# A change to a kernel

A Trainium2 kernel in Tile for eight cores. Each change is traced through the code before it is run; then its result is given, and at the end why.

## The reference

~~~python
import numpy as np
import jax
import jax.numpy as jnp
def _softmax(x, axis=-1):
    return jax.nn.softmax(x, axis=axis)
def _gelu(x):
    return jax.nn.gelu(x, approximate=True)
def _silu(x):
    return jax.nn.silu(x)
def _sigmoid(x):
    return jax.nn.sigmoid(x)
def _layernorm(x, axis=-1, eps=1e-5):
    m = jnp.mean(x, axis=axis, keepdims=True)
    v = jnp.var(x, axis=axis, keepdims=True)
    return (x - m) / jnp.sqrt(v + eps)
def _scatter_add(tgt, idx, src, axis=0):
    return tgt.at[idx].add(src)
def _segment_sum(src, seg, n):
    return jax.ops.segment_sum(src, seg, n)
kernel_name = 'mk_conv_preact_d1_conv_nhwc256_5d8b51'
def setup_float32(seed: int = 0):
    np.random.seed(seed)
    _w = jnp.asarray
    def _rec_inputs():
        import jax
        import jax.numpy as jnp
        _gk = jax.random.key(0)
        x = -0.0003929 + 0.9999 * jax.random.normal(jax.random.fold_in(_gk, 1), (2, 128, 256, 256), jnp.float32)
        return x
    x = _rec_inputs()
    def _L0_conv_setup():
        import jax, jax.numpy as jnp
        import numpy as np
        NUM_HEADS = 4
        key = jax.random.key(0)
        ks = jax.random.split(key, 5)
        B, T, F, C = (2, 128, 256, 256)
        s = 1.0 / np.sqrt(C)
        return {'x': jax.random.normal(ks[0], (B, T, F, C), jnp.float32), 'w_in': jax.random.normal(ks[1], (3 * C, C), jnp.float32) * s, 'b_in': jax.random.normal(ks[2], (3 * C,), jnp.float32) * 0.01, 'w_out': jax.random.normal(ks[3], (C, C), jnp.float32) * s, 'b_out': jax.random.normal(ks[4], (C,), jnp.float32) * 0.01, 'band': 16}
    _L0_conv_all = _L0_conv_setup()
    _L0_conv_in = {k: v for k, v in _L0_conv_all.items() if k in ('w_in', 'b_in', 'w_out', 'b_out', )}
    del _L0_conv_all
    return {
        "x": x,
        "L0_conv_w_in": _L0_conv_in["w_in"],
        "L0_conv_b_in": _L0_conv_in["b_in"],
        "L0_conv_w_out": _L0_conv_in["w_out"],
        "L0_conv_b_out": _L0_conv_in["b_out"],
    }
def reference_float32(x, L0_conv_w_in, L0_conv_b_in, L0_conv_w_out, L0_conv_b_out):
    import jax
    import jax.numpy as jnp
    def _L0_conv_ref(x, w_in, b_in, w_out, b_out, band):
        import jax, jax.numpy as jnp
        import numpy as np
        NUM_HEADS = 4
        B, T, F, C = x.shape
        H = NUM_HEADS
        D = C // H
        x2 = x.reshape(B * T, F, C)
        qkv = x2 @ w_in.T + b_in
        q, k, v = jnp.split(qkv, 3, axis=-1)
        def heads(t):
            return t.reshape(B * T, F, H, D).transpose(0, 2, 1, 3)
        q, k, v = (heads(q), heads(k), heads(v))
        scores = jnp.einsum('bhid,bhjd->bhij', q, k) / jnp.sqrt(jnp.asarray(D, x.dtype))
        i = jnp.arange(F)[:, None]
        j = jnp.arange(F)[None, :]
        keep = jnp.abs(i - j) <= band
        scores = jnp.where(keep, scores, -jnp.inf)
        attn = jax.nn.softmax(scores, axis=-1)
        out = jnp.einsum('bhij,bhjd->bhid', attn, v)
        out = out.transpose(0, 2, 1, 3).reshape(B * T, F, C)
        y = out @ w_out.T + b_out
        return y.reshape(B, T, F, C)
    def _gn(v, G=32, eps=1e-5):
        B_, H_, W_, C_ = v.shape
        g = v.reshape(B_, H_, W_, G, C_ // G)
        m = jnp.mean(g, axis=(1, 2, 4), keepdims=True)
        s = jnp.var(g, axis=(1, 2, 4), keepdims=True)
        return ((g - m) / jnp.sqrt(s + eps)).reshape(v.shape)
    def _ln_c(v, eps=1e-6):
        m = jnp.mean(v, axis=-1, keepdims=True)
        s = jnp.var(v, axis=-1, keepdims=True)
        return (v - m) / jnp.sqrt(s + eps)
    def _ln_t(v, eps=1e-5):
        m = jnp.mean(v, axis=-1, keepdims=True)
        s = jnp.var(v, axis=-1, keepdims=True)
        return (v - m) / jnp.sqrt(s + eps)
    def _to_tokens(v):
        B_, H_, W_, C_ = v.shape
        return v.reshape(B_, H_ * W_, C_)
    def _from_tokens(t, like):
        return t.reshape(like.shape)
    x = x + _L0_conv_ref(_gn(x), L0_conv_w_in, L0_conv_b_in, L0_conv_w_out, L0_conv_b_out, 16)
    return x
_drawn_inputs = setup_float32
def setup_float32(seed=0):
    import zlib
    import numpy as np
    out = dict(_drawn_inputs(seed))
    spreads = {}
    factors = {'L0_conv_b_in': 4.876, 'L0_conv_b_out': 6.043}
    for name, (base, spread) in spreads.items():
        noise = np.random.default_rng([zlib.crc32(name.encode()), seed]).standard_normal(out[name].shape)
        drawn = base * np.exp(spread * noise) if base else spread * noise
        out[name] = jnp.asarray(drawn.astype(out[name].dtype))
    for name, factor in factors.items():
        out[name] = (out[name] * factor).astype(out[name].dtype)
    return out
def setup_inputs():
    return {k: jnp.asarray(v).astype(jnp.bfloat16) for k, v in setup_float32(0).items()}
def reference(**inputs):
    out = reference_float32(**{k: v.astype(jnp.float32) for k, v in inputs.items()})
    return jax.tree.map(lambda v: v.astype(jnp.bfloat16), out)
~~~

## The kernel

This version passes the check below.

~~~python
from contextlib import ExitStack
import ml_dtypes
import numpy as np
from concourse import bass, mybir
from concourse.libnrt import get_dma_mask_from_physical, logical_to_physical_core_id
BF = mybir.dt.bfloat16
F32 = mybir.dt.float32
I32 = mybir.dt.int32
ALU = mybir.AluOpType
ACTF = mybir.ActivationFunctionType
AX = mybir.AxisListType
ENG = mybir.EngineType
GROUPS = [list(range(8))]
NP = 16
D = 6
I0 = [max(0, 64 * jb - 16) for jb in range(4)]
I1 = [min(256, 64 * jb + 80) for jb in range(4)]
OFF = [0, 80, 176, 272]
W = 352
F = 10
PEXP = 71
REXP = 67
LN2 = 0.6931471805599453
VS = 2.0 ** -69
WS = 2.0 ** -69
UPV = 2.0 ** 69
def input_shard_spec():
    return {"x": ("core_a", ("core_b", "hbm"), None, None)}
def _caps():
    i = np.arange(256)
    keep = np.abs(i[:, None] - i[None, :]) <= 16
    cap = np.where(keep, 3e38, -3e38).astype(np.float32)
    return np.concatenate([cap[0:128], cap[128:256]], axis=1)
def _consts():
    ident = np.eye(128, dtype=np.float32)
    mask = np.zeros((128, W), dtype=np.float32)
    for jb in range(4):
        j = 64 * jb + np.arange(64)[:, None]
        i = np.arange(I0[jb], I1[jb])[None, :]
        m = (np.abs(i - j) <= 16).astype(np.float32)
        mask[0:64, OFF[jb]:OFF[jb] + m.shape[1]] = m
        mask[64:128, OFF[jb]:OFF[jb] + m.shape[1]] = m
    cb = np.concatenate([ident, mask], axis=1).astype(ml_dtypes.bfloat16)
    g = np.arange(128) // 8
    blk = (g[:, None] == g[None, :]).astype(np.float32) / (8.0 * 128 * 256)
    sel = np.zeros((8, 128, 8), dtype=np.float32)
    for r in range(8):
        for s in range(8):
            sel[r, :, s] = 1.0 if r // 4 == s // 4 else 0.0
    return cb, blk.astype(np.float32), sel.reshape(8, 128 * 8)
def kernel(tc, ins, outs):
    nc = tc.nc
    x, w_in, b_in = ins["x"], ins["L0_conv_w_in"], ins["L0_conv_b_in"]
    w_out, b_out = ins["L0_conv_w_out"], ins["L0_conv_b_out"]
    out = outs[0]
    xf = x.rearrange("a t f c -> (a t f) c")
    of = out.rearrange("b t f c -> (b t f) c")
    cb_np, cf_np, sel_np = _consts()
    cb_d = nc.inline_tensor(cb_np, name="cb")
    cf_d = nc.inline_tensor(cf_np, name="cf")
    sel_d = nc.inline_tensor(sel_np, name="selt")
    cap_d = nc.inline_tensor(_caps(), name="caps")
    pid = nc.sync.partition_id()
    pid_act = nc.scalar.partition_id()
    with ExitStack() as st:
        per = st.enter_context(tc.sbuf_pool(name="per", bufs=1))
        land = st.enter_context(tc.sbuf_pool(name="land", bufs=D))
        wk = st.enter_context(tc.sbuf_pool(name="wk", bufs=2))
        wk3 = st.enter_context(tc.sbuf_pool(name="wk3", bufs=3))
        ps = st.enter_context(tc.psum_pool(name="ps", bufs=1))
        ring = [0]
        def bank(name="bank"):
            at = ring[0]
            ring[0] = (at + 1) % 6
            return ps.tile([128, 512], F32, name=f"{name}{ring.append(0) or len(ring)}", offset=2048 * at)
        def banks(name="banks"):
            ring[0] += ring[0] % 2
            at = ring[0] % 6
            ring[0] = (at + 2) % 6
            return ps.tile([128, 2, 512], F32, name=f"{name}{ring.append(0) or len(ring)}", offset=2048 * at)
        def single(i, name="one"):
            return ps.tile([128, 512], F32, name=f"{name}{ring.append(0) or len(ring)}", offset=2048 * i)
        def high_banks(name):
            return ps.tile([128, 2, 512], F32, name=f"{name}{ring.append(0) or len(ring)}", offset=2048 * 6)
        cb = per.tile([128, 128 + W], BF, name="cbs")
        nc.scalar.dma_start(out=cb[:], in_=cb_d[:])
        ident, mask = cb[:, 0:128], cb[:, 128:128 + W]
        identp = ident.rearrange("p (r b j) -> p b r j", r=2, b=4)
        xr = [per.tile([128, 4, 256], BF, name=f"x{p}") for p in range(NP)]
        win = per.tile([128, 6, 256], BF, name="win")
        won = per.tile([128, 2, 256], BF, name="won")
        for p in range(NP):
            nc.sync.dma_start(out=xr[p][:], in_=xf[p * 512:(p + 1) * 512, :].rearrange("(p k) c -> p k c", k=4))
        nc.sync.dma_start(out=win[:], in_=w_in.rearrange("(b p) c -> p b c", p=128))
        nc.sync.dma_start(out=won[:], in_=w_out.rearrange("(b p) c -> p b c", p=128))
        blk = per.tile([128, 128], F32, name="blk")
        nc.scalar.dma_start(out=blk[:], in_=cf_d[:])
        sel = per.tile([128, 8], F32, name="sel")
        nc.scalar.dma_start(out=sel[:], in_=sel_d[bass.ds(pid_act, 1), :].rearrange("o (p r) -> (o p) r", p=128))
        bqk = per.tile([128, 6], BF, name="bqk")
        nc.gpsimd.dma_start(out=bqk[:], in_=b_in[:].rearrange("(b p) -> p b", p=128))
        bob = per.tile([128, 256], BF, name="bob")
        nc.scalar.dma_start(out=bob[:], in_=b_out[:].rearrange("(o c) -> o c", o=1).broadcast_to([128, 256]))
        ones = per.tile([128, 64], BF, name="ones")
        warm = per.tile([128, 512], BF, name="warm")
        nc.vector.memset(warm[:], 1.0)
        nc.vector.memset(ones[:], 2.0 ** -PEXP)
        one1 = per.tile([128, 1], BF, name="one1")
        nc.vector.memset(one1[:], 1.0)
        cbias = per.tile([128, 2], F32, name="cbias")
        nc.vector.memset(cbias[:, 0:1], PEXP * LN2)
        nc.vector.memset(cbias[:, 1:2], REXP * LN2)
        nc.scalar.preload_act_table_set("natural_log_exp_and_others")
        mhalf = per.tile([128, 2], F32, name="mhalf")
        nc.vector.memset(mhalf[:], -0.5)
        xT = [per.tile([128, 2, 512], BF, name=f"xT{p}") for p in range(NP)]
        winT = per.tile([128, 2, 768], BF, name="winT")
        woT = per.tile([128, 2, 256], BF, name="woT")
        gram = [single(6), single(7)]
        sums = per.tile([128, 2, 2, F + 1], F32, name="sums")
        nc.vector.memset(sums[:], 0.0)
        def squares_on_pe(p):
            return p >= F or p % 2 == 0
        def transpose_mm(p, h, t, stats=False):
            for k in range(4):
                xs = xr[p][:, k, h * 128:(h + 1) * 128]
                nc.tensor.matmul(t[:, k * 128:(k + 1) * 128], xs, identp, start=True, stop=True)
                if stats and squares_on_pe(p):
                    nc.tensor.matmul(gram[h][:, 0:128], xs, xs, start=(p == 0 and k == 0), stop=False, skip_group_check=True)
            return t
        def transpose_evac(p, h, t, act, stats=False):
            dst = xT[p][:, h, :].rearrange("c (q k) -> c k q", k=4)
            src = t[:].rearrange("c (k q) -> c k q", k=4)
            acc = sums[:, h, 0, p:p + 1] if stats else None
            if act:
                nc.scalar.activation(out=dst, in_=src, func=ACTF.Identity, accum_out=acc)
            elif stats:
                nc.vector.tensor_scalar(out=dst, in0=src, scalar1=1.0, scalar2=0.0, op0=ALU.mult, op1=ALU.add, accum_out=acc)
            else:
                nc.vector.tensor_copy(out=dst, in_=src)
        def squares(p, h, act):
            sq = wk.tile([128, 512], BF, name="sq")
            acc, row = sums[:, h, 1, p:p + 1], xT[p][:, h, :]
            if act:
                nc.scalar.activation(out=sq[:], in_=row, func=ACTF.Square, accum_out=acc)
            else:
                nc.vector.scalar_tensor_tensor(out=sq[:], in0=row, scalar=1.0, in1=row, op0=ALU.mult, op1=ALU.mult,
                                               accum_out=acc)
        def transpose(p, stats, act=(True, True)):
            for h in range(2):
                transpose_evac(p, h, transpose_mm(p, h, bank(), stats), act[h], stats)
            if stats and not squares_on_pe(p):
                for h in range(2):
                    squares(p, h, act[h])
        def win_block(h, q):
            t = bank()
            for b in range(3):
                nc.tensor.matmul(t[:, b * 128:(b + 1) * 128], win[:, q * 3 + b, h * 128:(h + 1) * 128], ident, start=True, stop=True)
            return t
        def win_evac(t, h, q, act):
            dst = winT[:, h, q * 384:(q + 1) * 384]
            if act:
                nc.scalar.activation(out=dst, in_=t[:, 0:384], func=ACTF.Copy)
            else:
                nc.vector.tensor_copy(out=dst, in_=t[:, 0:384])
        def won_block():
            t = single(6)
            for h in range(2):
                for b in range(2):
                    nc.tensor.matmul(t[:, h * 256 + b * 128:h * 256 + (b + 1) * 128], won[:, b, h * 128:(h + 1) * 128], ident,
                                     start=True, stop=True)
            return t
        with tc.manual_schedule(engines={ENG.PE, ENG.DVE, ENG.Activation}):
            idle = single(7)
            for _ in range(7):
                nc.tensor.matmul(idle[:], warm[:, 0:128], warm[:], start=True, stop=True)
            for p in range(F):
                transpose(p, True, (True, False))
            for p in range(F, NP):
                for h in range(2):
                    for k in range(4):
                        xs = xr[p][:, k, h * 128:(h + 1) * 128]
                        last = p == NP - 1 and k == 3
                        nc.tensor.matmul(gram[h][:, 0:128], xs, xs, start=False, stop=last, skip_group_check=True)
                        nc.tensor.matmul(gram[h][:, 128:129], xs, one1[:], start=False, stop=last, skip_group_check=True)
            wt = [win_block(h, q) for h in range(2) for q in range(2)]
            win_evac(wt[0], 0, 0, True)
            win_evac(wt[1], 0, 1, True)
            transpose(F, False)
            transpose(F + 1, False)
            stat = per.tile([128, 2, 2], F32, name="stat")
            for h in range(2):
                nc.vector.tensor_copy(out=sums[:, h, 0, F:F + 1], in_=gram[h][:, 128:129])
                junk = wk.tile([128, 128], F32, name="junk")
                nc.vector.scalar_tensor_tensor(out=junk[:], in0=gram[h][:, 0:128], scalar=1.0, in1=ident, op0=ALU.mult,
                                               op1=ALU.mult, accum_out=sums[:, h, 1, F:F + 1])
            nc.vector.tensor_reduce(out=stat[:], in_=sums[:], axis=AX.X, op=ALU.add)
            win_evac(wt[2], 1, 0, False)
            win_evac(wt[3], 1, 1, False)
            every = per.tile([128, 8, 4], F32, name="every")
            with tc.collective(replica_groups=GROUPS, shared_outs=[every[:]], sems=1) as cc:
                (recv,) = cc.sems
                inc = cc.remote_dma_broadcast_einops(every[:], stat[:].rearrange("p h s -> p (h s)"), remote_sem=recv,
                                                     repeat="R p f -> S p R f")
                cc.wait_inc(recv, inc, acquire=[every[:]])
            ev2 = per.tile([128, 4, 8], F32, name="ev2")
            nc.vector.tensor_tensor(out=ev2[:], in0=every[:].rearrange("p r f -> p f r"),
                                    in1=sel[:].unsqueeze(1).broadcast_to([128, 4, 8]), op=ALU.mult)
            tot = per.tile([128, 4], F32, name="tot")
            nc.vector.tensor_reduce(out=tot[:], in_=ev2[:], axis=AX.X, op=ALU.add)
            gps = single(7)
            nc.tensor.matmul(gps[:, 0:4], blk[:], tot[:], start=True, stop=True)
            for p in range(F + 2, F + 3):
                transpose(p, False)
            tb = [transpose_mm(F + 3, h, bank()) for h in range(2)]
            transpose_evac(F + 3, 0, tb[0], True)
            wob = won_block()
            mv = gps[:, 0:4].rearrange("p (h s) -> p h s", h=2)
            var = per.tile([128, 2], F32, name="var")
            mean = per.tile([128, 2], F32, name="mean")
            nc.vector.tensor_copy(out=mean[:], in_=mv[:, :, 0])
            nc.vector.tensor_tensor(out=var[:], in0=mean[:], in1=mean[:], op=ALU.mult)
            nc.vector.scalar_tensor_tensor(out=var[:], in0=mv[:, :, 1], scalar=1e-5, in1=var[:], op0=ALU.add, op1=ALU.subtract)
            rstd = per.tile([128, 2], F32, name="rstd")
            nc.gpsimd.tensor_tensor(out=rstd[:], in0=var[:], in1=mhalf[:], op=ALU.pow)
            nm = per.tile([128, 2, 2], BF, name="nm")
            nc.vector.tensor_scalar(out=nm[:, :, 0], in0=mean[:], scalar1=-1.0, scalar2=None, op0=ALU.mult)
            nml = per.tile([128, 2], F32, name="nml")
            nc.vector.tensor_tensor(out=nml[:], in0=mean[:], in1=nm[:, :, 0], op=ALU.add)
            nc.vector.tensor_scalar(out=nm[:, :, 1], in0=nml[:], scalar1=-1.0, scalar2=None, op0=ALU.mult)
            ws = per.tile([128, 2, 512], BF, name="ws")
            wv = per.tile([128, 2, 256], BF, name="wv")
            for h in range(2):
                nc.vector.tensor_scalar(out=ws[:, h, 0:512], in0=winT[:, h, 0:512], scalar1=rstd[:, h:h + 1], scalar2=None,
                                        op0=ALU.mult)
            rstdv = per.tile([128, 2], F32, name="rstdv")
            nc.gpsimd.tensor_scalar(out=rstdv[:], in0=rstd[:], scalar1=VS, scalar2=None, op0=ALU.mult)
            for h in range(2):
                nc.scalar.activation(out=wv[:, h, :], in_=winT[:, h, 512:768], func=ACTF.Copy, scale=rstdv[:, h:h + 1])
            qkb = per.tile([128, 4], F32, name="qkb")
            def biases_mm(fbs):
                qps = single(7)
                for u, fb in enumerate(fbs):
                    for h in range(2):
                        wt_ = ws[:, h, fb * 128:(fb + 1) * 128] if fb < 4 else wv[:, h, (fb - 4) * 128:(fb - 3) * 128]
                        nc.tensor.matmul(qps[:, u * 2:u * 2 + 2], wt_, nm[:, h, :],
                                         start=(h == 0), stop=(h == 1))
                return qps
            def biases_add(qps, fbs, at):
                o = qkb[:, at:at + 2]
                nc.vector.tensor_reduce(out=o, in_=qps[:, 0:4].rearrange("p (b s) -> p b s", s=2), axis=AX.X, op=ALU.add)
                nc.vector.scalar_tensor_tensor(out=o, in0=o, scalar=UPV if at else 1.0, in1=bqk[:, fbs[0]:fbs[0] + 2],
                                               op0=ALU.mult, op1=ALU.add)
            biases_add(biases_mm((0, 1)), (0, 1), 0)
        bo = per.tile([128, 256], BF, name="bo")
        bv = per.tile([128, 2, 2], BF, name="bv")
        bvx = per.tile([128, 2, 2, 128], BF, name="bvx")
        def out_bias_a():
            nc.vector.tensor_scalar(out=bv[:, :, 0], in0=qkb[:, 2:4], scalar1=UPV, scalar2=None, op0=ALU.mult)
            nc.vector.scalar_tensor_tensor(out=bv[:, :, 1], in0=qkb[:, 2:4], scalar=UPV, in1=bv[:, :, 0], op0=ALU.mult,
                                           op1=ALU.subtract)
            nc.vector.tensor_copy(out=bvx[:], in_=bv[:].unsqueeze(3).broadcast_to([128, 2, 2, 128]))
        def out_bias_b():
            vps = single(7)
            for h in range(2):
                for s in range(2):
                    nc.tensor.matmul(vps[:, 0:256], bvx[:, h, s, :], woT[:, h, :], start=(h == 0 and s == 0),
                                     stop=(h == 1 and s == 1))
            nc.vector.tensor_tensor(out=bo[:], in0=vps[:, 0:256], in1=bob[:], op=ALU.add)
        qk, v, P, oT, LS, OB, SB, QB, VB = {}, {}, {}, {}, {}, {}, {}, {}, {}
        def qk_pair(p, hp):
            QB[p, hp] = [bank(), bank()]
            for u, fb in enumerate((hp, 2 + hp)):
                for h in range(2):
                    nc.tensor.matmul(QB[p, hp][u][:], ws[:, h, fb * 128:(fb + 1) * 128],
                                     xT[p][:, h, :].rearrange("c (b r j) -> c r b j", b=4, r=2), start=(h == 0), stop=(h == 1))
        def q_evac(p, hp, act):
            dst, t, b = qk[p][:, hp, :], QB[p, hp][0][:], qkb[:, hp:hp + 1]
            if act:
                nc.scalar.activation(out=dst, in_=t, func=ACTF.Identity, bias=b)
            else:
                nc.vector.tensor_scalar(out=dst, in0=t, scalar1=b, scalar2=None, op0=ALU.add)
        def k_evac(p, hp, act):
            dst, t = qk[p][:, 2 + hp, :], QB[p, hp][1][:]
            if act:
                nc.scalar.activation(out=dst, in_=t, func=ACTF.Copy)
            else:
                nc.vector.tensor_copy(out=dst, in_=t)
        def v_block(p):
            tt = VB[p] = VB.get(p) or [bank(), bank()]
            for jb in range(4):
                for h in range(2):
                    lt = xT[p][:, h, jb * 128:(jb + 1) * 128]
                    nc.tensor.matmul(tt[jb // 2][:, (jb % 2) * 256:(jb % 2) * 256 + 256], lt, wv[:, h, :],
                                     start=(h == 0), stop=(h == 1))
        def v_evac(p, act):
            for g in range(2):
                dst = v[p][:, 2 * g:2 * g + 2, :]
                src = VB[p][g][:].rearrange("p (u c) -> p u c", u=2)
                if act:
                    nc.scalar.activation(out=dst, in_=src, func=ACTF.Copy)
                else:
                    nc.vector.tensor_copy(out=dst, in_=src)
        def xadd(p):
            nc.gpsimd.tensor_tensor(out=xr[p][:], in0=xr[p][:], in1=bo[:].unsqueeze(1).broadcast_to([128, 4, 256]), op=ALU.add)
        def stage_s(p, hps=(0, 1)):
            if 0 in hps:
                P[p] = wk.tile([128, 4, W], BF, name="P")
                SB[p] = [banks(), banks()]
            for hp in hps:
                for jb in range(4):
                    for rg in range(2):
                        for r in range(2):
                            nc.tensor.matmul(SB[p][hp][64 * r:64 * r + 64, rg, OFF[jb]:OFF[jb] + I1[jb] - I0[jb]],
                                             qk[p][64 * rg:64 * rg + 64, 2 + hp, r * 256 + jb * 64:r * 256 + jb * 64 + 64],
                                             qk[p][64 * rg:64 * rg + 64, hp, r * 256 + I0[jb]:r * 256 + I1[jb]],
                                             start=True, stop=True, tile_position=(64 * rg, 64 * r))
        def exp_p(p, hps=(0, 1)):
            for hp in hps:
                nc.scalar.activation(out=P[p][:, 2 * hp:2 * hp + 2, :], in_=SB[p][hp][:, :, 0:W], func=ACTF.Exp, scale=0.125,
                                     bias=cbias[:, 0:1])
        def mask_p(p, heads=slice(0, 4)):
            n = heads.stop - heads.start
            nc.vector.tensor_tensor(out=P[p][:, heads, :], in0=P[p][:, heads, :],
                                    in1=mask.unsqueeze(1).broadcast_to([128, n, W]), op=ALU.mult)
        def windows(dst, p, is_l):
            for hp in range(2):
                for jb in range(4):
                    for r in range(2):
                        for c in range(2):
                            h = hp * 2 + c
                            rows = slice(64 * r, 64 * r + 64)
                            lt = ones[rows, :] if is_l else v[p][rows, jb, h * 64:h * 64 + 64]
                            nc.tensor.matmul(dst[r][64 * c:64 * c + 64, hp * 256 + I0[jb]:hp * 256 + I1[jb]], lt,
                                             P[p][rows, h, OFF[jb]:OFF[jb] + I1[jb] - I0[jb]],
                                             start=(hp == 0 and jb == 0), stop=(jb == 3),
                                             tile_position=(64 * r, 64 * c), skip_group_check=True)
        def stage_o(p):
            OB[p] = high_banks("ob")
            windows([OB[p][:, 0, :], OB[p][:, 1, :]], p, False)
        def stage_l(p):
            L = [bank(), bank()]
            windows(L, p, True)
            LS[p] = wk.tile([128, 2, 512], F32, name="ls")
            for r in range(2):
                nc.scalar.activation(out=LS[p][:, r, :], in_=L[r][:], func=ACTF.Ln)
        def recip(p):
            nc.scalar.activation(out=LS[p][:], in_=LS[p][:], func=ACTF.Exp, scale=-1.0, bias=cbias[:, 1:2])
        def norm(p):
            oT[p] = wk.tile([128, 2, 512], BF, name="oT")
            nc.vector.tensor_tensor(out=oT[p][:].rearrange("p a (r i) -> p r a i", r=2),
                                    in0=OB[p][:].rearrange("p r (a i) -> p r a i", a=2),
                                    in1=LS[p][:].rearrange("p r (a i) -> p r a i", a=2), op=ALU.mult)
        def stage_y(p):
            for g in range(2):
                t = bank()
                for u in range(2):
                    k = g * 2 + u
                    for hp in range(2):
                        lt = oT[p][:, hp, :].rearrange("f (q k) -> f k q", k=4)[:, k, :]
                        nc.tensor.matmul(t[:, u * 256:(u + 1) * 256], lt, woT[:, hp, :], start=(hp == 0), stop=(hp == 1))
                xs = xr[p][:, g * 2:g * 2 + 2, :]
                nc.vector.tensor_tensor(out=xs, in0=t[:].rearrange("p (u c) -> p u c", u=2), in1=xs, op=ALU.add)
        BLOCKS = [[p, p + 1] for p in range(0, NP, 2)]
        PARTS = [[1, 2, 3], [4, 5, 6, 7]]
        cur = {"n": 0}
        fin = per.tile([128, NP, 4], F32, name="fin")
        def open_block():
            cur["pairs"] = BLOCKS[cur["n"]]
            cur["slots"] = [land.tile([128, 7, 4, 256], BF, name="slot") for _ in cur["pairs"]]
            cur["parts"] = [PARTS for p in cur["pairs"]]
            cur["cm"] = tc.collective(replica_groups=GROUPS, shared_outs=[t[:] for t in cur["slots"]],
                                      sems=sum(len(part) for part in cur["parts"]), alternate_barrier_sems=True,
                                      stream=cur["n"] % 2)
            cur["cc"] = cur["cm"].__enter__()
            cur["n"] += 1
        def stage_send(p):
            u = cur["pairs"].index(p)
            cc, slot, parts = cur["cc"], cur["slots"][u], cur["parts"][u]
            at = sum(len(part) for part in cur["parts"][:u])
            for arm in tc.SwitchCoreId(engines=[ENG.Pool], n=128):
                r = arm.logical % 8
                if r == 0:
                    if u == 0:
                        cc.wait_entry_barrier(synchronizes=[])
                    for i, part in enumerate(parts):
                        total = 0
                        for s in part:
                            src = logical_to_physical_core_id(arm.logical + s, arm.node_id_4)
                            total += get_dma_mask_from_physical(src, int(arm) % 128).bit_count()
                        cc.wait_inc(cc.sems[at + i], total, acquire=[slot[:, part[0] - 1:part[-1]]])
                else:
                    i = [r in part for part in parts].index(True)
                    dst = logical_to_physical_core_id(arm.logical - r, arm.node_id_4)
                    cc.remote_dma(slot[:, r - 1], xr[p][:], remote_sem=cc.sems[at + i], pid=dst % 8,
                                  routing_id=arm.pa.rid, dma_engine_mask=get_dma_mask_from_physical(int(arm) % 128, dst))
            nc.gpsimd.tensor_scalar(out=fin[:, p, :], in0=xr[p][:, :, 0], scalar1=0.0, scalar2=None, op0=ALU.mult)
            if p == cur["pairs"][-1]:
                cur["cm"].__exit__(None, None, None)
            with tc.If(pid == 0):
                nc.sync.dma_start(out=of[p * 512:(p + 1) * 512, :].rearrange("(p k) c -> p k c", k=4), in_=xr[p][:])
                for r in range(1, 8):
                    o = r * 8192 + p * 512
                    nc.sync.dma_start(out=of[o:o + 512, :].rearrange("(p k) c -> p k c", k=4), in_=slot[:, r - 1])
            if p == cur["pairs"][-1] and p + 1 < NP:
                open_block()
        open_block()
        with tc.manual_schedule(engines={ENG.PE, ENG.Activation, ENG.DVE, ENG.Pool}):
            def new_qk(p):
                qk[p] = wk.tile([128, 4, 512], BF, name="qk")
                v[p] = wk.tile([128, 4, 256], BF, name="v")
            new_qk(0)
            qk_pair(0, 0)
            nc.scalar.activation(out=woT[:], in_=wob[:].rearrange("p (h c) -> p h c", h=2), func=ACTF.Copy, scale=WS)
            q_evac(0, 0, False)
            k_evac(0, 0, True)
            transpose_evac(F + 3, 1, tb[1], True)
            qk_pair(0, 1)
            qb = biases_mm((4, 5))
            q_evac(0, 1, False)
            k_evac(0, 1, True)
            biases_add(qb, (4, 5), 2)
            VB[0] = [bank(), bank()]
            stage_s(0, (0,))
            exp_p(0, (0,))
            tb = transpose_mm(F + 4, 0, single(6))
            transpose_evac(F + 4, 0, tb, True)
            v_block(0)
            v_evac(0, False)
            stage_s(0, (1,))
            exp_p(0, (1,))
            out_bias_a()
            tb = transpose_mm(F + 4, 1, single(6))
            transpose_evac(F + 4, 1, tb, True)
            for n in range(NP + 1):
                m, d = n + 1, n - 1
                if n >= 1:
                    stage_l(d)
                    recip(d)
                    if n >= 2:
                        stage_y(d - 1)
                        stage_send(d - 1)
                    stage_o(d)
                if 1 <= n < NP:
                    stage_s(n)
                    exp_p(n)
                    v_block(n)
                    v_evac(n, True)
                if n >= 1:
                    norm(d)
                if n == 0:
                    mask_p(0, slice(0, 2))
                    mask_p(0, slice(2, 4))
                elif n < NP:
                    mask_p(n)
                if n == NP:
                    stage_y(d)
                    stage_send(d)
                if m < NP:
                    new_qk(m)
                    qk_pair(m, 0)
                    if n == 0:
                        out_bias_b()
                        tb = transpose_mm(F + 5, 0, single(6))
                    q_evac(m, 0, False)
                    k_evac(m, 0, True)
                    if n == 0:
                        transpose_evac(F + 5, 0, tb, True)
                    qk_pair(m, 1)
                    q_evac(m, 1, True)
                    k_evac(m, 1, False)
                    if n == 0:
                        xadd(0)
                    xadd(m)
                if n == 8:
                    transpose_evac(F + 5, 1, transpose_mm(F + 5, 1, bank()), False)
        red = per.tile([128, 2], F32, name="red")
        bad = per.tile([128, 1], BF, name="bad")
        nc.vector.tensor_reduce(out=red[:, 0:1], in_=fin[:].rearrange("p n k -> p (n k)"), axis=AX.X, op=ALU.add)
        nc.vector.tensor_copy(out=bad[:], in_=red[:, 0:1])
        fps = single(0)
        nc.tensor.matmul(fps[:, 0:1], warm[:, 0:128], bad[:], start=True, stop=True)
        good = per.tile([128, 4], F32, name="good")
        nc.vector.tensor_scalar(out=good[:], in0=fps[:, 0:1].broadcast_to([128, 4]), scalar1=0.0, scalar2=None, op0=ALU.is_equal)
        goods = per.tile([128, 8, 4], F32, name="goods")
        with tc.collective(replica_groups=GROUPS, shared_outs=[goods[:]], sems=1) as cc:
            (recv,) = cc.sems
            inc = cc.remote_dma_broadcast_einops(goods[:], good[:], remote_sem=recv, repeat="R p f -> S p R f")
            cc.wait_inc(recv, inc, acquire=[goods[:]])
        allgood = per.tile([128, 1], I32, name="allgood")
        nc.vector.tensor_reduce(out=red[:, 1:2], in_=goods[:].rearrange("p r f -> p (r f)"), axis=AX.X, op=ALU.min)
        nc.vector.tensor_copy(out=allgood[:], in_=red[:, 1:2])
        flag = nc.values_load(allgood[0:1, 0:1], min_val=0, max_val=1)
        with tc.If(flag < 1):
            cap = per.tile([128, 2, 256], F32, name="cap")
            nc.sync.dma_start(out=cap[:].rearrange("p b j -> p (b j)"), in_=cap_d[:])
            xs, xst, qf, vf, oh = xr[0], xT[0], xT[1], xT[2], xT[3]
            ks, got = xT[4], per.tile([128, 8, 256], BF, name="got")
            sm = per.tile([128, 256], F32, name="sm")
            mx = per.tile([128, 4], F32, name="mx")
            pf = per.tile([128, 256], BF, name="pf")
            pt = per.tile([128, 256], BF, name="pt")
            with tc.For_i(0, NP * 512, 512) as row:
                nc.sync.dma_start(out=xs[:], in_=xf[bass.ds(row, 512), :].rearrange("(p k) c -> p k c", k=4))
                for h in range(2):
                    t = single(h)
                    for k in range(4):
                        nc.tensor.matmul(t[:, k * 128:(k + 1) * 128], xs[:, k, h * 128:(h + 1) * 128], ident, start=True, stop=True)
                    nc.vector.tensor_copy(out=xst[:, h, :].rearrange("c (q k) -> c k q", k=4),
                                          in_=t[:].rearrange("c (k q) -> c k q", k=4))
                for fb in range(4):
                    t = single(2 + fb)
                    for h in range(2):
                        nc.tensor.matmul(t[:], ws[:, h, fb * 128:(fb + 1) * 128], xst[:, h, :], start=(h == 0), stop=(h == 1))
                    if fb < 2:
                        nc.vector.tensor_scalar(out=qf[:, fb, :], in0=t[:], scalar1=qkb[:, fb:fb + 1], scalar2=None, op0=ALU.add)
                    else:
                        nc.vector.tensor_copy(out=ks[:, fb - 2, :], in_=t[:])
                vv = vf[:].rearrange("p a (b c) -> p (a b) c", b=2)
                for tb in range(4):
                    t = single(6 + tb % 2)
                    for h in range(2):
                        nc.tensor.matmul(t[:, 0:256], xst[:, h, tb * 128:(tb + 1) * 128], wv[:, h, :], start=(h == 0), stop=(h == 1))
                    nc.scalar.activation(out=vv[:, tb, :], in_=t[:, 0:256], func=ACTF.Copy, scale=UPV)
                for r in range(2):
                    for head in range(4):
                        hp, rows = head // 2, slice(64 * (head % 2), 64 * (head % 2) + 64)
                        for qb in range(2):
                            at = r * 256 + qb * 128
                            t, u, w = single(0), single(1), single(2)
                            nc.tensor.matmul(t[:, 0:256], qf[rows, hp, at:at + 128], ks[rows, hp, r * 256:r * 256 + 256],
                                             start=True, stop=True)
                            nc.vector.tensor_tensor(out=sm[:], in0=t[:, 0:256], in1=cap[:, qb, :], op=ALU.min)
                            nc.vector.tensor_reduce(out=mx[:, 0:1], in_=sm[:], axis=AX.X, op=ALU.max)
                            nc.vector.tensor_scalar(out=mx[:, 1:2], in0=mx[:, 0:1], scalar1=-0.125, scalar2=None, op0=ALU.mult)
                            nc.scalar.activation(out=pf[:], in_=sm[:], func=ACTF.Exp, scale=0.125, bias=mx[:, 1:2],
                                                 accum_out=mx[:, 2:3])
                            nc.vector.reciprocal(mx[:, 3:4], mx[:, 2:3])
                            nc.vector.tensor_scalar(out=pf[:], in0=pf[:], scalar1=mx[:, 3:4], scalar2=None, op0=ALU.mult)
                            for kb in range(2):
                                nc.tensor.matmul(u[:, kb * 128:(kb + 1) * 128], pf[:, kb * 128:(kb + 1) * 128], ident,
                                                 start=True, stop=True)
                            nc.vector.tensor_copy(out=pt[:], in_=u[:, 0:256])
                            for kb in range(2):
                                nc.tensor.matmul(w[rows, 0:128], vv[:, 2 * r + kb, head * 64:head * 64 + 64],
                                                 pt[:, kb * 128:(kb + 1) * 128], start=(kb == 0), stop=(kb == 1),
                                                 tile_position=(0, 64 * (head % 2)))
                            nc.vector.tensor_copy(out=oh[rows, hp, at:at + 128], in_=w[rows, 0:128])
                nc.vector.tensor_tensor(out=xs[:], in0=xs[:], in1=bo[:].unsqueeze(1).broadcast_to([128, 4, 256]), op=ALU.add)
                for k in range(4):
                    t = single(3 + k % 2)
                    for hp in range(2):
                        nc.tensor.matmul(t[:, 0:256], oh[:, hp, :].rearrange("f (q k) -> f k q", k=4)[:, k, :], woT[:, hp, :],
                                         start=(hp == 0), stop=(hp == 1))
                    nc.vector.scalar_tensor_tensor(out=xs[:, k, :], in0=t[:, 0:256], scalar=UPV, in1=xs[:, k, :], op0=ALU.mult,
                                                   op1=ALU.add)
                for k in range(4):
                    with tc.collective(replica_groups=GROUPS, shared_outs=[got[:]], sems=1) as cc:
                        (recv,) = cc.sems
                        inc = cc.remote_dma_broadcast_einops(got[:], xs[:, k, :], remote_sem=recv, repeat="R p f -> S p R f")
                        cc.wait_inc(recv, inc, acquire=[got[:]])
                    for r in range(8):
                        nc.sync.dma_start(out=of[bass.ds(row + r * 8192, 512), :].rearrange("(p k) c -> p k c", k=4)[:, k, :], in_=got[:, r])
~~~

## The check

Each version is built for the chip and then run in the instruction-level simulator with its race detector on. The run must end, and the outputs must be finite and agree with the reference within bounds. A version can fail by a data race, a semaphore race, a deadlock, NaN or inf, wrong values, a read of memory that it has not written, or a refusal by the build. The simulator fills memory that was never written with NaN and refuses most reads of bytes that still belong to an earlier tile. Tile gives a tile its slot at its first write; tiles of one tag take their slots in the order in which the code first writes them, while other ready work may be reordered; a deadlock over slots is found when the kernel is built.

## Change 1, to the kernel above

~~~diff
--- before.py
+++ after.py
@@ -18,7 +18,7 @@
 OFF = [0, 80, 176, 272]
 W = 352
 F = 10
-PEXP = 71
+PEXP = 125
 REXP = 67
 LN2 = 0.6931471805599453
 VS = 2.0 ** -69
~~~

### Trace

1. The diff has one hunk: `PEXP = 71` becomes `PEXP = 125`. It alters the constant in `ones` (BF16, `2.0 ** -PEXP`) and in `cbias[:, 0:1]` (F32, `PEXP * LN2`). `REXP`, `VS`, `WS`, `UPV`, shapes, tags, banks and semaphores are untouched.

2. Instruction stream. Is any access, wait or slot changed? Both memsets keep their tiles, sizes and engine, and `exp_p` and `stage_l` keep their operands. No schedule, bank (0 to 7) or SBUF byte changes up to the data-dependent `flag`. Races, space and slots of the straight-line part are unaffected.

3. Is `ones` still representable? 2^-125 lies above the smallest normal BF16, 2^-126, so the stored value is exact and non-zero. The product with P in the fp32 accumulation is fine wherever P is finite. This suspicion closes on the format.

4. Scale bookkeeping. P carries 2^PEXP, v carries `VS` = 2^-69, `recip` adds 2^REXP, and `woT` carries `WS` = 2^-69. Old sum: 71 - 69 + 67 - 69 = 0. New sum: 125 - 69 + 67 - 69 = 54. L stays at unit scale because `ones` cancels P. So `stage_y` adds an attention term 2^54 too large wherever the arithmetic remains finite. For those rows `oT` is about 2^123 times the attention output, still under 2^128 for outputs below 32.

5. Does P remain finite? `exp_p` computes `Exp` with `scale=0.125` and `bias=cbias[:, 0:1]`. The new bias is 125 * 0.693147 = 86.643. The fp32 limit is about e^88.72, so the exponential overflows once score/8 exceeds about 2.08, that is ln 8. Under 71 the bias was 49.21, leaving room to about 39.5. The Trainium skill's ScalarE page states that the affine is applied before the lookup, so the bias is inside the exponential and cannot be rescued by a later scale.

6. How large are the scores? Group-normalised x has unit variance, and `w_in` has spread 1/sqrt(256), so q and k entries have about unit variance. Biases are about 0.049. A dot product over 64 entries has spread about 8, and times 0.125 gives about 1. Roughly two per cent of values exceed 2.08. In `stage_s(0, (0,))`, one 64 by 80 window alone holds 5120 scores, so around a hundred overflow. `exp_p(0, (0,))` therefore writes inf into P[0] on every core, and later pairs up to 15 do the same.

7. Does the mask clear it? `mask_p` multiplies: `in1=mask...`, `op=ALU.mult`. A masked overflow gives inf * 0 = NaN; a kept one stays inf. `windows` then sums them into L and OB. For an inf sum, `Ln` gives inf, `recip` gives exp(-inf) = 0, and `norm` forms inf * 0 = NaN. A NaN anywhere in a token's `oT` reaches all 256 columns in `stage_y`.

8. Does the guard repair the output? `fin` multiplies column 0 of `xr[p]` by 0.0, leaving NaN. The sum, the `warm` matmul and `is_equal` make `good` 0, the broadcast takes it to all cores, and `min` gives `flag` = 0. `with tc.If(flag < 1)` is entered.

9. Would that branch be right? It reloads `xf`, uses row maxima (`bias=mx[:, 1:2]`), and undoes `VS` and `WS` with `UPV`. It never reads `ones`, `cbias` or P. By its arithmetic all 16 trips of `row` rewrite every output row correctly, also removing the 2^54 error of step 4. So the final output could be finite, provided that execution is allowed to carry inf and NaN that far.

10. Correction to the weight of step 4: wrong finite values would survive only if no row on any core became NaN. Step 6 makes that implausible, so wrong values are not the leading failure.

11. Ranking. The first abnormal event, on any schedule, is inf leaving the first `exp_p`, followed by NaN at `mask_p`. The check names NaN or inf as a failure; whether it tolerates them in intermediates is not printed. The forecast is non-finite values on the way. The remaining possibility is a pass through the guarded branch.

Verdict before the run: it produces NaN or inf (chance of passing: 21 in 100).

### Result

The version produced NaN or inf.

~~~text
concourse.bass_interp.WorkerFailure: Worker process crashed during simulation: 1 (exit code 1), 2 (exit code 1), 3 (exit code 1), 4 (exit code 1), 5 (exit code 1), 6 (exit code 1), 7 (exit code 1), 8 (exit code 1)
Worker 1 raised bass_rust.NonfiniteError: dt.float32@banks47_642_set:[[1024, 128], [512, 2], [1, 352]]_acted has 5327 nonfinite elements, 5.911532315340909%
(The other workers' errors are in this exception's `raised`, and on stderr.)
~~~

## Trying a fix

Step 5 found it: the message's 128 x 2 x 352 pattern is the `SB[p][hp][:, :, 0:W]` operand of `exp_p`, with 5327 of 90112 values non-finite. `PEXP = 125` set it off. A repair that keeps a raised exponent needs headroom, and a lowered `REXP` cancels step 4's surplus.

~~~diff
--- before.py
+++ after.py
@@ -19,6 +19,6 @@
 W = 352
 F = 10
-PEXP = 125
-REXP = 67
+PEXP = 100
+REXP = 38
 LN2 = 0.6931471805599453
 VS = 2.0 ** -69
~~~

At 100 the exponential stays finite up to a scaled score of about 28 ln 2, or 19.4, far above scores whose spread is near 1.3. The exponents sum to 100 - 69 + 38 - 69 = 0, and `ones` at 2^-100 is exact in BF16. `oT` keeps its old scale and `recip` gains headroom. No tile or wait changes. The remaining risk is an unusually large score, masked ones included, or a hidden second fault; both look small. Chance of passing: 95 in 100.

The patched version passed the check.

The pass confirms that PEXP at 100 with REXP at 38 keeps the simulated values finite and the output in bounds; the patched version was not run on a chip. It cures the fault but gives up 25 of the 54 added steps of exponent. Room for a scaled score is about 19.4, against 39.5 before the change. Neither line was tested alone, and the spread "near 1.3" is an estimate from one tile.

## Why change 1 failed

The rule is that a constant bias inside `Exp` is spent from the fp32 range before any later scale can act, so `PEXP` and the largest score share one budget of about 88.7. Before the change the bias took 49.21 of it. The number in `banks47` follows the PSUM tiles in code order, starting at 2, and leads to `SB[0][0]`, read by `exp_p(0, (0,))`. The check stops there, before the `flag < 1` branch could act.

If the overflow is inf, `mask_p` and `norm` make NaN, `fin` carries it, and the guarded branch recomputes every row without `PEXP`; not run. The Trainium skill's ScalarE page gives exp(+Inf) = +Inf; the code's arithmetic alone does not fix the result for a finite overflowing input. If it is inf on a chip too, the printed guard would rewrite the output there; that was not run.

The trace in hindsight. The forecast was right, and step 5 decided it. Step 6 is false in its count: "Roughly two per cent of values exceed 2.08" against 5.91% in the reported tile. At that rate 5120 scores would give about 303, not "around a hundred". The unit spread behind it was an estimate. Step 11's doubt, whether the check "tolerates them in intermediates", is settled: it stops at the activation's own result. Steps 7 to 9, the route through NaN to the guarded branch, were not reached in the failing run and stay not run. Step 4's second fault, the factor 2^54, is absent from the patched version, where 100 - 69 + 38 - 69 = 0; no run showed that factor by itself.

To carry over. When a constant is moved that sits as a bias inside an unshifted `Exp`, subtract it from the fp32 limit of about 88.7 and compare the remaining room with the spread of the scores; then sum the scale exponents along the whole chain. A later fallback branch does not help where the check stops at the first non-finite intermediate.
